# A change to a kernel

A Trainium2 kernel in raw Bass. Each change is traced through the code before it is run; then its result is given, and at the end why.

## The inputs

The reference program's inputs, by name, type and shape:

~~~text
x: float32 [16, 128, 256]
ctx_2048: float32 [16, 128, 256]
mask_BxS2_bk0: bool [16, 128]
g_xattn: float32 [2]
g_ffn: float32 [2]
L0_xattn_time_decay: float32 [256]
L0_xattn_time_first: float32 [256]
L0_ffn_SU_ug: float32 [256]
L0_ffn_SU_dp: float32 [1024]
L0_ffn_Wscale_ug: float32 [2048]
L0_ffn_Wscale_dp: float32 [256]
L0_ffn_W_up: float32 [1024, 256]
L0_ffn_W_gate: float32 [1024, 256]
L0_ffn_W_down: float32 [256, 1024]
L1_ffn_A: float32 [8, 64, 256]
L1_ffn_Bw: float32 [8, 256, 64]
L1_ffn_Wg: float32 [8, 256]
~~~

## The kernel

This version passes the check below. Parts that the changes do not touch are left out, as marked.

~~~python
import concourse.bass as bass
from concourse import mybir
from contextlib import ExitStack
B, T, D = 16, 128, 256
INTER = 1024
EXPERTS, RANK = 8, 64
P = 128
KH = D // P
GB = 2
GROUPS = B // GB
GW = GB * D
TW = GB * T
MI = INTER // P
ER = EXPERTS * RANK
ME = ER // P
PAIRS = MI // 2
LN_EPS = 1e-5
MASKED = -1e30 * D ** 0.5
SCALING = 4.0
PREP = 4 * KH
N_SCALE = 2.0 ** 6
W_SCALE = 2.0 ** 6
H_SCALE = 2.0 ** -26
# ... lines 24 to 27 left out
C_TD, C_U, C_SUG, C_SUD, C_WSG, C_WSU, C_G, C_WDP = 0, 2, 4, 6, 14, 22, 30, 34
VECS = C_WDP + D
STEPS = dict(
    wkv_dve="stats0 stats1 aggr0 aggr1 var shift scan_b ev1 den scan_a y0 rden0 rden1 y x1 "
            "stats0n stats1n aggr0n aggr1n varn shiftn",
# ... lines 33 to 35 left out
    ffn_pe="nT gate0 up0 gate1 up1 gate2 up2 gate3 up3 down",
    ffn_act="hi tanh0 tanh1 tanh2 tanh3 hhi0 hhi1 tanh4 tanh5 tanh6 tanh7 hhi2 hhi3",
# ... lines 38 to 41 left out
    att_dve="stats0 stats1 aggr0 aggr1 var shift rmax nbias valid rsum coef x3_0 x3_1 "
            "stats0n stats1n aggr0n aggr1n varn shiftn",
# ... lines 44 to 52 left out
def after(stage, step, g):
    return g * len(STEPS[stage]) + (STEPS[stage].index(step) + 1)
def flamingo_kernel(nc, x_tok, ctx_tok, ctx_chan, mask_row, vecs, w_up_t, w_gate_t, w_down_t,
# ... lines 56 to 64 left out
    with ctx:
# ... lines 66 to 72 left out
        vec = sb("vec", [P, VECS])
        had = sb("had", [P, 2 * P])
        ident = sb("ident", [P, P])
        ident_b = sb("ident_b", [P, P], bf16)
        raw_up = sb("raw_up", [P, KH, INTER])
        raw_gate = sb("raw_gate", [P, KH, INTER])
        raw_down = sb("raw_down", [P, MI, D])
        bfly = sb("bfly", [P, MI, D])
        w_down = raw_up[:, :, :].rearrange("p k (m d) -> p (k m) d", d=D)
        a_w = sb("a_w", [P, KH, ER])
        b_w = sb("b_w", [P, ME, D])
        wg_w = sb("wg_w", [P, KH, EXPERTS])
        up_h = [sb(f"up_h{k}", [P, KH, INTER], f16) for k in range(2)]
        gate_h = [sb(f"gate_h{k}", [P, KH, INTER], f16) for k in range(2)]
        down_h = [sb(f"down_h{k}", [P, MI, D], f16) for k in range(2)]
        a_h = [sb(f"a_h{k}", [P, KH, ER], f16) for k in range(2)]
        b_h = [sb(f"b_h{k}", [P, ME, D], f16) for k in range(2)]
        wg_h = [sb(f"wg_h{k}", [P, KH, EXPERTS], f16) for k in range(2)]
# ... lines 91 to 97 left out
        small = sb("small", [P, 40])
        expd, lam = small[:, 0:2], small[:, 2:4]
        neg_m, u_m = small[:, 4:6], small[:, 6:8]
        tg = small[:, 8:12]
        tg4 = small[:, 12:13]
        hwsg = small[:, 16:24]
        frow = small[:, 24:32]
        amax = sb("amax", [P, 6])
        gmax = sb("gmax", [P, 6])
        ginv = sb("ginv", [P, 6])
        sus = sb("sus", [P, 2, KH])
        wsc = sb("wsc", [P, 4])
        unsc = sb("unsc", [P, 3])
        wdp = sb("wdp", [P, D])
        neg_half = sb("neg_half", [P, GB])
        n1, n2, n3, n4 = (sb(f"n{k}", [P, GB, D]) for k in (1, 2, 3, 4))
# ... lines 114 to 133 left out
        h_h = [sb(f"h_h{k}", [P, MI, TW], f16) for k in range(2)]
# ... lines 135 to 146 left out
        hc, hm_f = (raw_gate[:, k, :].rearrange("p (m t) -> p m t", t=TW) for k in range(2))
        hm_h = [sb(f"hm_h{k}", [P, ME, TW], f16) for k in range(2)]
        tp_a = pb("tp_a")
        tp_b = pb("tp_b")
        gate_p = [pb("gate_p0"), pb("gate_p1")]
        up_p = [pb("up_p0"), pb("up_p1")]
        down_p = pb("down_p")
        mix_p = pb("mix_p")
        def sem(name):
            return ctx.enter_context(nc.semaphore(name))
        S = {k: sem(k) for k in STEPS}
        x0_in, vec_in, v0_in = sem("x0_in"), sem("vec_in"), sem("v0_in")
        consts_in = sem("consts_in")
        up_in, gate_in, down_in = sem("up_in"), sem("gate_in"), sem("down_in")
        rest_in = sem("rest_in")
        small_in = sem("small_in")
        setup_act, setup_dve, setup_pool = sem("setup_act"), sem("setup_dve"), sem("setup_pool")
        prep_pe, prep_evac = sem("prep_pe"), sem("prep_evac")
        prep_lo = sem("prep_lo")
        up_max, gate_max, down_max, moe_max = (sem(f"{k}_max") for k in ("up", "gate", "down", "moe"))
        up_all, gate_all, down_all, moe_all = (sem(f"{k}_all") for k in ("up", "gate", "down", "moe"))
        ug_scaled, down_scaled, moe_scaled = (sem(f"{k}_scaled") for k in ("ug", "down", "moe"))
        prep_down, down_f32 = sem("prep_down"), sem("down_f32")
        down_hi, down_lo, moe_hi, moe_lo = (sem(k) for k in ("down_hi", "down_lo", "moe_hi", "moe_lo"))
        bfly_done, small_ready = sem("bfly_done"), sem("small_ready")
        stored = sem("stored")
        scale_steps = sem("scale_steps")
        act_passed, dve_passed, pool_passed = sem("act_passed"), sem("dve_passed"), sem("pool_passed")
        block = ctx.enter_context(nc.Block())
        def pass_wait(eng, passed, g):
            if not isinstance(g, int):
                eng.sem_inc(passed, 1)
        def xg(g, b=None):
# ... lines 180 to 188 stand in the diff
            for i in (0, 1):
                run(i, **flags(i))
            with eng.Fori(2, GROUPS - 1) as i:
                run(i, **flags(2))
            for i in range(GROUPS - 1, GROUPS + 2):
                run(i, **flags(i))
        @block.sync
        def _(sp):
            sp.dma_start(x_all[:, 0:GW], x_tok[:, 0:GW]).then_inc(x0_in, 16)
            sp.dma_start(vec[:, :], vecs).then_inc(vec_in, 16)
            sp.dma_start(ident[:, :], ident_in).then_inc(consts_in, 16)
            sp.dma_start(v_all[:, 0:GW], ctx_chan[:, 0:GW]).then_inc(v0_in, 16)
            sp.dma_start(had[:, :], hadamard).then_inc(consts_in, 16)
            sp.dma_start(raw_up[:, :, :], w_up_t).then_inc(up_in, 16)
            sp.dma_start(raw_gate[:, :, :], w_gate_t).then_inc(gate_in, 16)
            sp.dma_start(raw_down[:, :, :], w_down_t).then_inc(down_in, 16)
            sp.dma_start(a_w[:, :, :], a_t).then_inc(small_in, 16)
            sp.dma_start(b_w[:, :, :], b_t).then_inc(small_in, 16)
            sp.dma_start(wg_w[:, :, :], wg_t).then_inc(small_in, 16)
# ... lines 208 to 213 left out
            def run(i, ffn, wkv, att, last):
# ... lines 215 to 221 left out
        def _(pool):
            pool.memset(neg_half[:, :], -0.5)
            pool.memset(ones[:, :], 1.0).then_inc(setup_pool, 1)
            def root(stage, src, k, g):
                pool.wait_ge(S[stage + "_dve"], after(stage + "_dve", src, g))
                nc.gpsimd.tensor_tensor(rstd[k][:, :], var[k][:, :], neg_half[:, :], ALU.pow)\
                    .then_inc(S[stage + "_pool"], 1)
            def wkv_weighted(g):
                pool.wait_ge(S["wkv_act"], after("wkv_act", "e2_1", g))
                pass_wait(pool, pool_passed, g)
                nc.gpsimd.tensor_tensor(ev2[:, :], e2[:, :], v_all[:, bass.ds(g * KH * TW, KH * TW)],
                                        ALU.mult).then_inc(S["wkv_pool"], 1)
# ... lines 234 to 238 left out
            def all_max(cols, ready, done):
                pool.wait_ge(ready, cols.stop - cols.start)
                nc.gpsimd.partition_all_reduce(gmax[:, cols], amax[:, cols], P, bass.bass_isa.ReduceOp.max)\
                    .then_inc(done, 1)
# ... lines 243 to 249 left out
            root("wkv", "var", 0, 0)
            all_max(slice(0, 1), up_max, up_all)
# ... lines 252 to 254 left out
            all_max(slice(1, 2), gate_max, gate_all)
# ... lines 256 to 260 left out
            root("wkv", "varn", 1, 0)
# ... lines 262 to 265 left out
            def setup_small():
                pool.wait_ge(small_in, 16 * 7)
                nc.gpsimd.tensor_scalar(mask_b[:, :], mask_u[:, :], -1.0, -MASKED, ALU.add, ALU.mult)\
                    .then_inc(small_ready, 1)
                nc.gpsimd.tensor_copy(ident_b[:, :], ident[:, :]).then_inc(small_ready, 1)
                nc.gpsimd.tensor_copy(expand[:, :], expand_f[:, :]).then_inc(small_ready, 1)
            def run(i, ffn, wkv, att, last):
                def low(p):
                    pool.wait_ge(S["ffn_act"], after("ffn_act", f"hhi{p}", i))
                    nc.gpsimd.tensor_tensor(h_h[1][:, 2 * p:2 * p + 2, :],
# ... lines 276 to 288 stand in the diff
                                            hm_h[0][:, 2 * j:2 * j + 2, :], ALU.subtract)\
                        .then_inc(S["moe_pool"], 1)
# ... lines 291 to 299 stand in the diff
                    wkv_numerator(i + 1)
                if ffn:
                    low(2)
                    low(3)
                if last:
                    mask_low(0)
# ... lines 306 to 316 stand in the diff
            def norm(stage, names, k, src, dst, g):
                act.wait_ge(S[stage + "_dve"], after(stage + "_dve", names, g))
                pass_wait(act, act_passed, g)
                for b in range(GB):
                    nc.scalar.activation(dst[:, b, :], src(b), ACT.Identity,
                                         bias=shift[k][:, b:b + 1], scale=rstd[k][:, b:b + 1])\
                        .then_inc(S[stage + "_act"], 1)
            def wkv_exps(g):
                act.wait_ge(S["wkv_pe"], after("wkv_pe", "nT", g))
                if not (isinstance(g, int) and g == 0):
# ... lines 327 to 333 left out
            nc.scalar.activation(expd, vec[:, C_TD:C_TD + 2], ACT.Exp).then_inc(setup_act, 1)
            nc.scalar.activation(tg, vec[:, C_G:C_G + 4], ACT.Tanh).then_inc(setup_act, 1)
            act.wait_ge(setup_act, 1)
            nc.scalar.activation(lam, expd, ACT.Exp, scale=-1.0).then_inc(setup_act, 1)
            act.wait_ge(x0_in, 16)
            norm("wkv", "shift", 0, lambda b: xg(0, b), n1, 0)
            act.wait_ge(setup_dve, 1)
            wkv_exps(0)
            def prep_hi(n):
# ... lines 343 to 359 stand in the diff
                    act.wait_ge(S["moe_pe"], after("moe_pe", f"h{j}", i - 1 - j))
                    nc.scalar.mul(hc[:, 2 * j:2 * j + 2, :],
                                  gate_p[j][:, :].rearrange("p (m t) -> p m t", m=2), M_SCALE)\
                        .then_inc(S["moe_act"], 1)
                def high(p):
                    act.wait_ge(S["ffn_dve"], after("ffn_dve", f"h{p}", i))
                    nc.scalar.copy(h_h[0][:, 2 * p:2 * p + 2, :],
                                   h_f[:, p % 2, :].rearrange("p (m t) -> p m t", m=2))\
                        .then_inc(S["ffn_act"], 1)
                def tanh(p):
# ... lines 370 to 372 left out
                    for m in (2 * p, 2 * p + 1):
                        c = slice(m % 2 * TW, (m % 2 + 1) * TW)
                        nc.scalar.activation(tanh_g[:, p % 2, c], gate_p[p % 2][:, c], ACT.Tanh,
                                             scale=hwsg[:, m:m + 1]).then_inc(S["ffn_act"], 1)
                if ffn:
                    act.wait_ge(S["ffn_pe"], after("ffn_pe", "nT", i))
                    nc.scalar.mul(n2h[0][:, :, :], tp_a[:, :].rearrange("p (k t) -> p k t", k=KH), N_SCALE)\
                        .then_inc(S["ffn_act"], 1)
                if last:
# ... lines 382 to 387 stand in the diff
                    norm("wkv", "shift", 0, lambda b: xg(i + 1, b), n1, i + 1)
                if att:
                    norm("att", "shift", 2, lambda b: xg(i - 1, b), n3, i - 1)
                if ffn:
# ... lines 392 to 397 stand in the diff
                    act.wait_ge(S["att_pe"], after("att_pe", "nT", i - 1))
                    copy("att", tp_b[:, :], n3T[:, :, :])
                if ffn:
                    high(1)
                    tanh(2)
                if first:
                    act.wait_ge(down_scaled, 1)
                    nc.scalar.activation(down_h[0][:, :, :], w_down[:, :, :], ACT.Copy,
                                         scale=wsc[:, 0:1]).then_inc(down_hi, 1)
                if att:
                    act.wait_ge(S["att_dve"], after("att_dve", "nbias", i - 1))
                    for b in range(GB):
                        nc.scalar.activation(prob[:, b, :], mix_p[:, b * T:(b + 1) * T], ACT.Exp,
                                             bias=nbias[:, b:b + 1], scale=D ** -0.5,
# ... lines 412 to 415 left out
                if att:
                    act.wait_ge(S["att_pe"], after("att_pe", "pT", i - 1))
                    copy("att", tp_b[:, 0:GB * T], probT[:, :, :])
# ... lines 419 to 426 left out
                if att:
                    norm("att", "shiftn", 3, lambda b: xg(i - 1, b), n4, i - 1)
                    act.wait_ge(S["moe_pe"], after("moe_pe", "nT", i - 1))
                    nc.scalar.mul(n4h[0][:, :, :], tp_b[:, :].rearrange("p (k t) -> p k t", k=KH), N_SCALE)\
                        .then_inc(S["moe_act"], 1)
                if wkv:
                    norm("wkv", "shiftn", 1, lambda b: xg(i + 1, b), n2, i + 1)
                if att:
                    act.wait_ge(S["moe_dve"], after("moe_dve", "diff", i - 1))
# ... lines 436 to 446 stand in the diff
            def moments(stage, k, g, suffix=""):
                name, s = stage + "_dve", S[stage + "_dve"]
                pass_wait(dve, dve_passed, g)
                for b in range(GB):
                    nc.vector.bn_stats(st[k][:, b, :], xg(g, b)).then_inc(s, 1)
                dve.wait_ge(s, after(name, "stats1" + suffix, g))
                pass_wait(dve, dve_passed, g)
# ... lines 454 to 457 left out
            def offsets(stage, k, g, suffix=""):
                dve.wait_ge(S[stage + "_pool"], after(stage + "_pool", "rstd" + suffix, g))
                nc.vector.scalar_tensor_tensor(shift[k][:, :], mv[k][:, :, 0], -1.0, rstd[k][:, :],
                                               ALU.mult, ALU.mult).then_inc(S[stage + "_dve"], 1)
            def wkv_sums(g):
# ... lines 463 to 465 left out
                nc.vector.tensor_tensor_scan(sum_b[:, 1:], decay[:, :], e1[:, :], 0.0,
                                             ALU.mult, ALU.add).then_inc(s, 1)
                pass_wait(dve, dve_passed, g)
                nc.vector.tensor_tensor(ev1[:, :], e1[:, :], vg, ALU.mult).then_inc(s, 1)
# ... lines 470 to 473 left out
                nc.vector.tensor_tensor_scan(sum_a[:, 1:], decay[:, :], ev1[:, :], 0.0,
                                             ALU.mult, ALU.add).then_inc(s, 1)
# ... lines 476 to 481 left out
            def wkv_quotient(g):
# ... lines 483 to 487 left out
                nc.vector.tensor_tensor(y3, num3, rden3, ALU.mult).then_inc(s, 1)
            def wkv_residual(g):
                s = S["wkv_dve"]
                dve.wait_ge(S["wkv_pe"], after("wkv_pe", "yT", g))
                dve.wait_ge(S["wkv_act"], after("wkv_act", "norm1", g))
                nc.vector.scalar_tensor_tensor(xg(g), tp_a[:, :], tg[:, 0:1], xg(g), ALU.mult, ALU.add)\
                    .then_inc(s, 1)
            def largest(col, w, done):
                nc.vector.tensor_reduce(amax[:, col:col + 1], w, AX.XY, ALU.max,
                                        apply_absolute_value=True).then_inc(done, 1)
            def inverse(cols, done, k):
                nc.vector.tensor_scalar(gmax[:, cols], gmax[:, cols], TINY, None, ALU.max).then_inc(done, 1)
                dve.wait_ge(done, k + 1)
                nc.vector.reciprocal(ginv[:, cols], gmax[:, cols]).then_inc(done, 1)
                dve.wait_ge(done, k + 2)
            def row_scales(w, ready):
                dve.wait_ge(ready, 1)
                inverse(slice(w, w + 1), scale_steps, 2 * w)
                nc.vector.tensor_scalar(sus[:, w, :], vec[:, C_SUG:C_SUG + KH], ginv[:, w:w + 1],
                                        W_SCALE * D ** -0.5, ALU.mult, ALU.mult).then_inc(ug_scaled, 1)
            def prep_low(n):
# ... lines 509 to 515 stand in the diff
            dve.wait_ge(x0_in, 16)
            moments("wkv", 0, 0)
            offsets("wkv", 0, 0)
            dve.wait_ge(vec_in, 16)
            nc.vector.memset(decay[:, :], 1.0)
            nc.vector.memset(sum_b[:, 0:1], 1.0)
            nc.vector.memset(sum_a[:, 0:1], 0.0)
            nc.vector.tensor_scalar(neg_m, vec[:, C_U:C_U + 2], 0.0, -1.0, ALU.max, ALU.mult)
            nc.vector.tensor_scalar(u_m, vec[:, C_U:C_U + 2], 0.0, None, ALU.min).then_inc(setup_dve, 1)
            dve.wait_ge(setup_act, 3)
            dve.wait_ge(setup_dve, 1)
            for k in range(KH):
                nc.vector.tensor_scalar(decay[:, k * TW:(k + 1) * TW], decay[:, k * TW:(k + 1) * TW],
                                        lam[:, k:k + 1], None, ALU.mult).then_inc(setup_dve, 1)
            dve.wait_ge(setup_dve, 3)
            nc.vector.memset(decay[:, :].rearrange("p (s t) -> p s t", t=T)[:, :, 0], 0.0)\
                .then_inc(setup_dve, 1)
            dve.wait_ge(setup_dve, 4)
            dve.wait_ge(up_in, 16)
            largest(0, raw_up[:, :, :], up_max)
# ... lines 536 to 583 stand in the diff
                    .then_inc(down_lo, 1)
            def measure_moe():
                dve.wait_ge(small_in, 16 * 7)
# ... lines 587 to 593 stand in the diff
                    nc.vector.tensor_scalar(wsc[:, n:n + 1], ginv[:, n + 2:n + 3], c, None, ALU.mult)
                nc.vector.tensor_scalar(unsc[:, 2:3], gmax[:, 5:6], 1 / (N_SCALE * L_SCALE), None, ALU.mult)
                nc.vector.tensor_tensor(unsc[:, 1:2], gmax[:, 3:4], gmax[:, 4:5], ALU.mult)\
                    .then_inc(moe_scaled, 1)
                dve.wait_ge(moe_scaled, 1)
# ... lines 599 to 604 stand in the diff
                                                   h[0][:, :, :], ALU.mult, ALU.subtract)\
                        .then_inc(moe_lo, 1)
                dve.wait_ge(setup_dve, 10)
            def run(i, ffn, wkv, att, last):
                def inner_z(p):
                    dve.wait_ge(S["ffn_act"], after("ffn_act", f"tanh{2 * p + 1}", i))
                    nc.vector.scalar_tensor_tensor(z_g[:, p % 2, :], tanh_g[:, p % 2, :], 1.0, gate_p[p % 2][:, :],
                                                   ALU.add, ALU.mult).then_inc(S["ffn_dve"], 1)
                def inner_h(p):
# ... lines 614 to 617 left out
                    nc.vector.scalar_tensor_tensor(h_f[:, p % 2, :], z_g[:, p % 2, :], H_SCALE, up_p[p % 2][:, :],
                                                   ALU.mult, ALU.mult).then_inc(S["ffn_dve"], 1)
                def inner(p):
                    inner_z(p)
                    inner_h(p)
                def low(dst, bank, stage):
                    dve.wait_ge(S[stage + "_act"], after(stage + "_act", "hi", i if stage == "ffn" else i - 1))
# ... lines 625 to 631 stand in the diff
                    dve.wait_ge(S["moe_pe"], after("moe_pe", f"mask{j}", g))
# ... lines 633 to 641 stand in the diff
                if att:
                    dve.wait_ge(S["ffn_dve"], after("ffn_dve", "x2", i - 1))
                    moments("att", 2, i - 1)
                if wkv:
                    offsets("wkv", 0, i + 1)
                if last:
                    masked(0)
                if att:
                    offsets("att", 2, i - 1)
                if ffn:
                    inner_z(0)
                if ffn:
# ... lines 654 to 667 stand in the diff
                    nc.vector.reduce_max(rmax, mix_p[:, 0:GB * T].rearrange("p (b t) -> p b t", b=GB),
                                         AX.X).then_inc(s, 1)
                    dve.wait_ge(s, after("att_dve", "rmax", g))
# ... lines 671 to 678 stand in the diff
                    dve.wait_ge(S["att_act"], after("att_act", "exp1", g))
# ... lines 680 to 689 stand in the diff
                    for b in range(GB):
                        nc.vector.scalar_tensor_tensor(xg(g, b), mix_p[:, b * D:(b + 1) * D],
                                                       acoef[:, b:b + 1], xg(g, b), ALU.mult, ALU.add)\
                            .then_inc(s, 1)
                    dve.wait_ge(s, after("att_dve", "x3_1", g))
                    moments("att", 3, g, "n")
                if wkv:
                    wkv_inverse(1, i + 1)
                if att:
# ... lines 699 to 704 stand in the diff
                                                   ALU.mult, ALU.add).then_inc(S["ffn_dve"], 1)
                if wkv:
                    wkv_residual(i + 1)
                    dve.wait_ge(S["wkv_dve"], after("wkv_dve", "x1", i + 1))
                    moments("wkv", 1, i + 1, "n")
                if att:
                    low(n4h, tp_b, "moe")
                if wkv:
                    offsets("wkv", 1, i + 1, "n")
                if last:
                    dve.wait_ge(S["out_pe"], after("out_pe", "y", i - 2))
                    for b in range(GB):
                        nc.vector.scalar_tensor_tensor(xg(i - 2, b), up_p[0][:, b * D:(b + 1) * D],
                                                       mcoef[:, b:b + 1], xg(i - 2, b), ALU.mult, ALU.add)\
                            .then_inc(S["out_dve"], 1)
                if att:
                    s, g = S["moe_dve"], i - 1
                    lg = mix_p[:, 0:GB * EXPERTS].rearrange("p (b e) -> p b e", b=GB)
# ... lines 723 to 729 left out
                    nc.vector.scalar_tensor_tensor(ranked[:, :, :], diff[:, :, :], 0.0, rk,
                                                   ALU.is_ge, ALU.mult).then_inc(s, 1)
# ... lines 732 to 734 left out
                    nc.vector.tensor_tensor(onehot[:, :, :], ranked[:, :, :],
                                            rtop.unsqueeze(2).broadcast_to([P, GB, EXPERTS]),
                                            ALU.is_equal).then_inc(s, 1)
                if att:
                    dve.wait_ge(S["moe_act"], after("moe_act", "exp", g))
                    nc.vector.reduce_sum(msum, pexp[:, :, :], AX.X).then_inc(s, 1)
                    dve.wait_ge(s, after("moe_dve", "rsum", g))
# ... lines 742 to 749 stand in the diff
            def to_channels(dst, src):
                for k in range(KH):
                    for b in range(GB):
                        c = k * TW + b * T
                        last = nc.tensor.transpose(dst[:, c:c + T], src[:, b, k * P:(k + 1) * P], ident[:, :])
                return last
            def y_to_tokens():
                for b in range(GB):
                    for k in range(KH):
                        last = nc.tensor.transpose(tp_a[:, b * D + k * P:b * D + (k + 1) * P],
                                                   y_t[:, k * TW + b * T:k * TW + (b + 1) * T], ident[:, :])
                return last
            def split_matmul(dst, lhs, rhs, first, last):
                for n, (a, b) in enumerate(((0, 0), (1, 0), (0, 1))):
                    o = nc.tensor.matmul(dst, lhs(a), rhs(b), start=first and n == 0, stop=last and n == 2)
                return o
            def prep(n):
                w, half, c = chunk(n)
                for k in range(KH):
                    sign = P if half and k else 0
                    last = nc.tensor.matmul(prep_bank[n][:, :], had[:, sign:sign + P],
                                            (raw_up, raw_gate)[w][:, k, c * 512:(c + 1) * 512],
                                            start=k == 0, stop=k == 1)
                last.then_inc(prep_pe, 1)
            pe.wait_ge(consts_in, 32)
# ... lines 775 to 798 stand in the diff
                def inner_product(w, p):
                    dst, weights, user = ((gate_p, gate_h, "z"), (up_p, up_h, "h"))[w]
                    if p >= 2:
                        pe.wait_ge(S["ffn_dve"], after("ffn_dve", f"{user}{p - 2}", i))
                    elif w == 0 and last:
                        pe.wait_ge(S["moe_act"], after("moe_act", f"hc{p}", i - 2))
                    for m in (2 * p, 2 * p + 1):
# ... lines 806 to 810 left out
                def ranks(j):
                    for m in (2 * j, 2 * j + 1):
                        for k in range(KH):
                            o = split_matmul(gate_p[j][:, m % 2 * TW:(m % 2 + 1) * TW],
                                             lambda a: a_h[a][:, k, m * P:(m + 1) * P],
# ... lines 816 to 823 left out
                def down(b):
                    for a, weights in ((0, (0, 1)), (1, (0,))):
                        for m in range(MI):
                            if b == 0 and m % 2 == 0:
                                p = m // 2
                                if a == 0:
                                    pe.wait_ge(S["ffn_act"], after("ffn_act", f"hhi{p}", i))
                                else:
                                    pe.wait_ge(S["ffn_pool"], after("ffn_pool", f"hlo{p}", i))
                            for w in weights:
                                o = nc.tensor.matmul(down_p[:, b * D:(b + 1) * D],
# ... lines 835 to 841 stand in the diff
                    to_channels(tp_a, n2).then_inc(S["ffn_pe"], 1)
                if last:
                    e = i - 2
                    ranks(1)
                    pe.wait_ge(S["moe_dve"], after("moe_dve", "onehot", e))
                    for b in range(GB):
                        o = nc.tensor.transpose(tp_b[0:EXPERTS, b * T // 2:(b + 1) * T // 2].bitcast(bf16),
                                                onehot[:, b, :], ident_b[:, :])
# ... lines 850 to 856 stand in the diff
                    pe.wait_ge(S["moe_act"], after("moe_act", "ohT", e))
                    mask(0, mix_p)
# ... lines 859 to 864 stand in the diff
                    to_channels(tp_a, n1).then_inc(S["wkv_pe"], 1)
                if ffn:
                    inner_product(1, 1)
# ... lines 868 to 877 stand in the diff
                    to_channels(tp_b, n3).then_inc(S["att_pe"], 1)
                if ffn:
                    inner_product(0, 2)
                    inner_product(1, 2)
                if att:
                    pe.wait_ge(S["att_act"], after("att_act", "nT", g))
                    for b in range(GB):
                        for k in range(KH):
                            nc.tensor.matmul(mix_p[:, b * T:(b + 1) * T], n3T[:, k, b * T:(b + 1) * T],
                                             v_all[:, bass.ds(g * GW + k * TW + b * T, T)],
                                             start=k == 0, stop=False)
                        o = nc.tensor.matmul(mix_p[:, b * T:(b + 1) * T], ones[:, :],
# ... lines 890 to 894 left out
                if att:
                    pe.wait_ge(S["att_act"], after("att_act", "exp1", g))
                    for b in range(GB):
                        o = nc.tensor.transpose(tp_b[:, b * T:(b + 1) * T], prob[:, b, :], ident[:, :])
# ... lines 899 to 901 left out
                if att:
                    pe.wait_ge(S["att_act"], after("att_act", "pT", g))
                    for b in range(GB):
                        o = nc.tensor.matmul(mix_p[:, b * D:(b + 1) * D], probT[:, b, :],
                                             c_all[:, bass.ds(g * GW + b * D, D)], start=True, stop=True)
                    o.then_inc(S["att_pe"], 1)
                if ffn:
                    if first:
                        pe.wait_ge(down_lo, 1)
                    down(0)
                    down(1).then_inc(S["ffn_pe"], 1)
                if wkv:
# ... lines 914 to 919 stand in the diff
                    pe.wait_ge(S["moe_pool"], after("moe_pool", "mlo1", e))
                    for b in range(GB):
                        for m in range(ME):
                            o = split_matmul(up_p[0][:, b * D:(b + 1) * D],
                                             lambda a: hm_h[a][:, m, b * T:(b + 1) * T],
                                             lambda a: b_h[a][:, m, :], m == 0, m == ME - 1)
                    o.then_inc(S["out_pe"], 1)
                if att:
                    pe.wait_ge(S["moe_dve"], after("moe_dve", "lo", g))
                    for b in range(GB):
                        for k in range(KH):
                            o = split_matmul(mix_p[:, b * EXPERTS:(b + 1) * EXPERTS],
                                             lambda a: n4h[a][:, k, b * T:(b + 1) * T],
                                             lambda a: wg_h[a][:, k, :], k == 0, k == KH - 1)
# ... lines 934 to 936 left out
def kernel(x, ctx_2048, mask_BxS2_bk0, g_xattn, g_ffn, L0_xattn_time_decay, L0_xattn_time_first,
# ... lines 938 to 950 left out
    vecs = np.concatenate([
        cols(L0_xattn_time_decay), cols(L0_xattn_time_first), cols(L0_ffn_SU_ug), cols(L0_ffn_SU_dp),
        cols(wug[INTER:]), cols(wug[:INTER]), np.broadcast_to(gates, (P, 4)),
        np.broadcast_to(np.asarray(L0_ffn_Wscale_dp), (P, D))], axis=1)
    had = np.ones((1, 1), np.float32)
    while had.shape[0] < P:
        had = np.block([[had, had], [had, -had]])
    arrays = {
        "x_tok": c(x.transpose(1, 0, 2)).reshape(P, B * D),
        "ctx_tok": c(ctx.transpose(1, 0, 2)).reshape(P, B * D),
# ... lines 961 to 966 left out
        "a_t": chunks(np.asarray(L1_ffn_A).reshape(ER, D).T),
        "b_t": chunks(np.asarray(L1_ffn_Bw).transpose(0, 2, 1).reshape(ER, D)),
        "wg_t": chunks(np.asarray(L1_ffn_Wg).T),
        "hadamard": np.concatenate([had, -had], axis=1).astype(np.float32),
# ... lines 971 to 977 left out
    out = nc.dram_tensor("out_tok", (P, B * D), mybir.dt.float32, kind="ExternalOutput").ap()
# ... lines 979 to 981 left out
    return c(np.asarray(got).reshape(T, B, D).transpose(1, 0, 2))
~~~

## The check

Each version is built for the chip and then run in the instruction-level simulator with its race detector on. The run must end, and the outputs must be finite and agree with the reference within bounds. A version can fail by a data race, a semaphore race, a deadlock, NaN or inf, wrong values, a read of memory that it has not written, or a refusal by the build. The simulator fills memory that was never written with NaN and refuses most reads of bytes that still belong to an earlier tile.

## Change 1, to the kernel above

~~~diff
--- before.py
+++ after.py
@@ -180,9 +180,13 @@
             if b is None:
                 return x_all[:, bass.ds(g * GW, GW)]
             return x_all[:, bass.ds(g * GW + b * D, D)]
-        prep_bank = [gate_p[0], gate_p[1], up_p[0], up_p[1], down_p, mix_p, tp_b, gate_p[0]]
+        prep_bank = [gate_p[0], gate_p[1], up_p[0], up_p[1], down_p, mix_p, tp_b, gate_p[1]]
+        down_bank = [tp_b, mix_p, down_p, tp_b]
+        by_arrival = [0, 1, 4, 5, 2, 3, 6, 7]
         def chunk(n):
             return n // 2 % 2, n % 2, n // 4
+        def arrived(n):
+            return by_arrival.index(n) + 1
         def pipeline(eng, run):
             def flags(i):
                 return dict(ffn=i < GROUPS, wkv=i + 1 < GROUPS, att=1 <= i <= GROUPS, last=i >= 2)
@@ -276,13 +280,11 @@
                                             h_f[:, p % 2, :].rearrange("p (m t) -> p m t", m=2),
                                             h_h[0][:, 2 * p:2 * p + 2, :], ALU.subtract)\
                         .then_inc(S["ffn_pool"], 1)
-                first = isinstance(i, int) and i == 0
+                first, second = (isinstance(i, int) and i == n for n in (0, 1))
                 if wkv:
                     root("wkv", "var", 0, i + 1)
                 if att:
                     root("att", "var", 2, i - 1)
-                if first:
-                    all_max(slice(2, 3), down_max, down_all)
                 def mask_low(j):
                     pool.wait_ge(S["moe_act"], after("moe_act", f"mhi{j}", i - 2))
                     nc.gpsimd.tensor_tensor(hm_h[1][:, 2 * j:2 * j + 2, :], hm_f[:, 2 * j:2 * j + 2, :],
@@ -291,9 +293,12 @@
                 if ffn:
                     low(0)
                 if first:
+                    setup_small()
                     pool.wait_ge(rest_in, 32)
                 if wkv:
                     wkv_weighted(i + 1)
+                if first:
+                    all_max(slice(2, 3), down_max, down_all)
                 if ffn:
                     low(1)
                 if wkv:
@@ -306,11 +311,10 @@
                     mask_low(1)
                 if att:
                     root("att", "varn", 3, i - 1)
+                if wkv:
+                    root("wkv", "varn", 1, i + 1)
                 if first:
                     all_max(slice(3, 6), moe_max, moe_all)
-                    setup_small()
-                if wkv:
-                    root("wkv", "varn", 1, i + 1)
             pipeline(pool, run)
         @block.scalar
         def _(act):
@@ -343,17 +347,17 @@
                 w, half, c = chunk(n)
                 if n in (0, 2):
                     act.wait_ge(ug_scaled, w + 1)
-                act.wait_ge(prep_pe, n + 1)
+                act.wait_ge(prep_pe, arrived(n))
                 nc.scalar.activation((up_h, gate_h)[w][0][:, half, c * 512:(c + 1) * 512],
                                      prep_bank[n][:, :], ACT.Copy, scale=sus[:, w, half:half + 1])\
                     .then_inc(prep_evac, 1)
-            for n in range(5):
+            for n in by_arrival[:6]:
                 prep_hi(n)
             norm("wkv", "shiftn", 1, lambda b: xg(0, b), n2, 0)
-            for n in range(5, PREP):
+            for n in by_arrival[6:]:
                 prep_hi(n)
             def run(i, ffn, wkv, att, last):
-                first = isinstance(i, int) and i == 0
+                first, second = (isinstance(i, int) and i == n for n in (0, 1))
                 def copy(stage, src, dst):
                     nc.scalar.copy(dst, src).then_inc(S[stage + "_act"], 1)
                 def ranks(j):
@@ -382,6 +386,8 @@
                     ranks(1)
                     act.wait_ge(S["moe_pe"], after("moe_pe", "ohT", i - 2))
                     copy("moe", tp_b[0:EXPERTS, 0:GB * T // 2].bitcast(bf16), onehotT[:, :, :])
+                if first:
+                    act.wait_ge(setup_dve, 5)
                 if ffn:
                     tanh(0)
                 if wkv:
@@ -392,6 +398,11 @@
                     tanh(1)
                 if wkv:
                     wkv_exps(i + 1)
+                if second:
+                    act.wait_ge(moe_scaled, 1)
+                    for n, (w, h) in enumerate(((a_w, a_h), (b_w, b_h), (wg_w, wg_h))):
+                        nc.scalar.activation(h[0][:, :, :], w[:, :, :], ACT.Copy,
+                                             scale=wsc[:, n + 1:n + 2]).then_inc(moe_hi, 1)
                 if ffn:
                     high(0)
                 if att:
@@ -436,11 +447,6 @@
                     nc.scalar.activation(pexp[:, :, :], diff[:, :, :], ACT.Exp, scale=unsc[:, 2:3])\
                         .then_inc(S["moe_act"], 1)
                     ranks(0)
-                if first:
-                    act.wait_ge(moe_scaled, 1)
-                    for n, (w, h) in enumerate(((a_w, a_h), (b_w, b_h), (wg_w, wg_h))):
-                        nc.scalar.activation(h[0][:, :, :], w[:, :, :], ACT.Copy,
-                                             scale=wsc[:, n + 1:n + 2]).then_inc(moe_hi, 1)
             pipeline(act, run)
         @block.vector
         def _(dve):
@@ -509,7 +515,7 @@
                 w, half, c = chunk(n)
                 dst = (up_h, gate_h)[w]
                 cc = slice(c * 512, (c + 1) * 512)
-                dve.wait_ge(prep_evac, n + 1)
+                dve.wait_ge(prep_evac, arrived(n))
                 nc.vector.scalar_tensor_tensor(dst[1][:, half, cc], prep_bank[n][:, :],
                                                sus[:, w, half:half + 1], dst[0][:, half, cc],
                                                ALU.mult, ALU.subtract).then_inc(prep_lo, 1)
@@ -536,48 +542,50 @@
             dve.wait_ge(v0_in, 16)
             wkv_sums(0)
             row_scales(0, up_all)
-            dve.wait_ge(gate_in, 16)
-            largest(1, raw_gate[:, :, :], gate_max)
-            prep_low(0)
-            prep_low(1)
             wkv_inverse(0, 0)
             wkv_inverse(1, 0)
             wkv_quotient(0)
+            dve.wait_ge(gate_in, 16)
+            largest(1, raw_gate[:, :, :], gate_max)
+            wkv_residual(0)
             row_scales(1, gate_all)
-            nc.vector.tensor_scalar(hwsg, vec[:, C_WSG:C_WSG + MI], gmax[:, 1:2],
-                                    0.5 / (N_SCALE * W_SCALE), ALU.mult, ALU.mult).then_inc(setup_dve, 1)
-            nc.vector.tensor_scalar(frow, vec[:, C_SUD:C_SUD + MI], gmax[:, 0:1],
-                                    1.0 / (N_SCALE * W_SCALE * H_SCALE), ALU.mult, ALU.mult)\
-                .then_inc(setup_dve, 1)
-            nc.vector.tensor_scalar(wdp[:, :], vec[:, C_WDP:C_WDP + D], tg[:, 2:3], INTER ** -0.5,
-                                    ALU.mult, ALU.mult).then_inc(setup_dve, 1)
-            wkv_residual(0)
             dve.wait_ge(S["wkv_dve"], after("wkv_dve", "x1", 0))
             moments("wkv", 1, 0, "n")
+            prep_low(0)
+            prep_low(1)
             offsets("wkv", 1, 0, "n")
-            dve.wait_ge(setup_dve, 7)
-            nc.vector.tensor_tensor(frow, frow, hwsg, ALU.mult).then_inc(setup_dve, 1)
-            for n in range(2, PREP):
-                prep_low(n)
-            dve.wait_ge(setup_dve, 8)
-            nc.vector.tensor_tensor(frow, frow, vec[:, C_WSU:C_WSU + MI], ALU.mult).then_inc(setup_dve, 1)
-            dve.wait_ge(setup_dve, 9)
+            prep_low(2)
+            prep_low(3)
+            def setup_scales():
+                nc.vector.tensor_scalar(hwsg, vec[:, C_WSG:C_WSG + MI], gmax[:, 1:2],
+                                        0.5 / (N_SCALE * W_SCALE), ALU.mult, ALU.mult).then_inc(setup_dve, 1)
+                nc.vector.tensor_scalar(frow, vec[:, C_SUD:C_SUD + MI], gmax[:, 0:1],
+                                        1.0 / (N_SCALE * W_SCALE * H_SCALE), ALU.mult, ALU.mult)\
+                    .then_inc(setup_dve, 1)
+                nc.vector.tensor_scalar(wdp[:, :], vec[:, C_WDP:C_WDP + D], tg[:, 2:3], INTER ** -0.5,
+                                        ALU.mult, ALU.mult).then_inc(setup_dve, 1)
+                dve.wait_ge(setup_dve, 7)
+                nc.vector.tensor_tensor(frow, frow, hwsg, ALU.mult).then_inc(setup_dve, 1)
+                dve.wait_ge(setup_dve, 8)
+                nc.vector.tensor_tensor(frow, frow, vec[:, C_WSU:C_WSU + MI], ALU.mult).then_inc(setup_dve, 1)
+                dve.wait_ge(setup_dve, 9)
             def scale_down():
                 for j in range(4):
                     dve.wait_ge(prep_down, j + 1)
                     for k in (2 * j, 2 * j + 1):
                         nc.vector.scalar_tensor_tensor(w_down[:, k, :],
-                                                       (tp_b, mix_p)[j % 2][:, k % 2 * D:(k % 2 + 1) * D],
+                                                       down_bank[j][:, k % 2 * D:(k % 2 + 1) * D],
                                                        frow[:, k:k + 1], wdp[:, :], ALU.mult, ALU.mult)\
                             .then_inc(down_f32, 1)
                 dve.wait_ge(down_f32, MI)
                 largest(2, w_down[:, :, :], down_max)
-            def halve_down():
+            def down_factors():
                 dve.wait_ge(down_all, 1)
                 inverse(slice(2, 3), scale_steps, 4)
                 nc.vector.tensor_scalar(wsc[:, 0:1], ginv[:, 2:3], L_SCALE, None, ALU.mult)
                 nc.vector.tensor_scalar(unsc[:, 0:1], gmax[:, 2:3], 1 / L_SCALE, None, ALU.mult)\
                     .then_inc(down_scaled, 1)
+            def down_low():
                 dve.wait_ge(down_hi, 1)
                 nc.vector.scalar_tensor_tensor(down_h[1][:, :, :], w_down[:, :, :], wsc[:, 0:1],
                                                down_h[0][:, :, :], ALU.mult, ALU.subtract)\
@@ -587,7 +595,7 @@
                 for col, w in ((3, a_w), (4, b_w), (5, wg_w)):
                     nc.vector.tensor_reduce(amax[:, col:col + 1], w[:, :, :], AX.XY, ALU.max,
                                             apply_absolute_value=True).then_inc(moe_max, 1)
-            def halve_moe():
+            def moe_factors():
                 dve.wait_ge(moe_all, 1)
                 inverse(slice(3, 6), scale_steps, 6)
                 for n, c in ((1, A_SCALE), (2, L_SCALE), (3, L_SCALE)):
@@ -599,6 +607,7 @@
                 nc.vector.tensor_scalar(tg4, tg[:, 3:4], unsc[:, 1:2],
                                         SCALING / (N_SCALE * A_SCALE * M_SCALE * L_SCALE),
                                         ALU.mult, ALU.mult).then_inc(setup_dve, 1)
+            def moe_low_halves():
                 for n, (w, h) in enumerate(((a_w, a_h), (b_w, b_h), (wg_w, wg_h))):
                     dve.wait_ge(moe_hi, n + 1)
                     nc.vector.scalar_tensor_tensor(h[1][:, :, :], w[:, :, :], wsc[:, n + 1:n + 2],
@@ -625,7 +634,7 @@
                     nc.vector.scalar_tensor_tensor(dst[1][:, :, :], bank[:, :].rearrange("p (k t) -> p k t", k=KH),
                                                    N_SCALE, dst[0][:, :, :], ALU.mult, ALU.subtract)\
                         .then_inc(S[stage + "_dve"], 1)
-                first = isinstance(i, int) and i == 0
+                first, second = (isinstance(i, int) and i == n for n in (0, 1))
                 def masked(j):
                     g, bank = i - 2, (mix_p, tp_b)[j]
                     dve.wait_ge(S["moe_act"], after("moe_act", f"hc{j}", g))
@@ -633,9 +642,13 @@
                     nc.vector.tensor_tensor(hm_f[:, 2 * j:2 * j + 2, :], hc[:, 2 * j:2 * j + 2, :],
                                             bank[:, :].rearrange("p (m t) -> p m t", m=2),
                                             ALU.mult).then_inc(S["moe_dve"], 1)
+                if first:
+                    setup_scales()
                 if ffn:
                     low(n2h, tp_a, "ffn")
                 if first:
+                    for n in range(4, PREP):
+                        prep_low(n)
                     dve.wait_ge(rest_in, 32)
                 if wkv:
                     moments("wkv", 0, i + 1)
@@ -654,14 +667,17 @@
                     inner_h(0)
                 if last:
                     masked(1)
+                if second:
+                    moe_factors()
                 if ffn:
                     inner(1)
+                if first:
+                    scale_down()
                 if wkv:
                     wkv_sums(i + 1)
-                if wkv:
                     wkv_inverse(0, i + 1)
                 if first:
-                    scale_down()
+                    down_factors()
                 if att:
                     s, g = S["att_dve"], i - 1
                     dve.wait_ge(S["att_pe"], after("att_pe", "scores", g))
@@ -671,8 +687,6 @@
                     nc.vector.tensor_scalar(nbias, rmax, -(D ** -0.5), None, ALU.mult).then_inc(s, 1)
                     nc.vector.tensor_scalar(valid, rmax, MASKED / 2, tg[:, 1:2], ALU.is_gt, ALU.mult)\
                         .then_inc(s, 1)
-                if first:
-                    halve_down()
                 if ffn:
                     inner(2)
                 if att:
@@ -680,10 +694,12 @@
                     nc.vector.reciprocal(rsum, psum_row).then_inc(s, 1)
                     dve.wait_ge(s, after("att_dve", "rsum", g))
                     nc.vector.tensor_tensor(acoef, rsum, valid, ALU.mult).then_inc(s, 1)
+                if first:
+                    down_low()
+                if second:
+                    moe_low_halves()
                 if ffn:
                     inner(3)
-                if first:
-                    measure_moe()
                 if att:
                     dve.wait_ge(S["att_pe"], after("att_pe", "pv", g))
                     dve.wait_ge(s, after("att_dve", "coef", g))
@@ -699,6 +715,8 @@
                     offsets("att", 3, g, "n")
                 if wkv:
                     wkv_quotient(i + 1)
+                if first:
+                    measure_moe()
                 if ffn:
                     dve.wait_ge(S["ffn_pe"], after("ffn_pe", "down", i))
                     nc.vector.scalar_tensor_tensor(xg(i), down_p[:, :], unsc[:, 0:1], xg(i),
@@ -742,8 +760,6 @@
                     nc.vector.reciprocal(mrinv, msum).then_inc(s, 1)
                     dve.wait_ge(s, after("moe_dve", "rinv", g))
                     nc.vector.tensor_scalar(mcoef, mrinv, tg4, None, ALU.mult).then_inc(s, 1)
-                if first:
-                    halve_moe()
             pipeline(dve, run)
         @block.tensor
         def _(pe):
@@ -775,24 +791,23 @@
             pe.wait_ge(S["wkv_act"], after("wkv_act", "norm1", 0))
             to_channels(tp_a, n1).then_inc(S["wkv_pe"], 1)
             pe.wait_ge(up_in, 16)
-            prep(0)
-            prep(1)
+            for n in by_arrival[:4]:
+                prep(n)
             pe.wait_ge(gate_in, 16)
-            for n in range(2, 5):
-                prep(n)
+            prep(by_arrival[4])
             pe.wait_ge(S["wkv_act"], after("wkv_act", "e2_1", 0))
             pe.wait_ge(S["wkv_dve"], after("wkv_dve", "y", 0))
             y_to_tokens().then_inc(S["wkv_pe"], 1)
-            prep(5)
-            prep(6)
-            pe.wait_ge(prep_lo, 1)
-            prep(7)
+            prep(by_arrival[5])
+            prep(by_arrival[6])
+            pe.wait_ge(prep_lo, 2)
+            prep(by_arrival[7])
             def transform_down():
                 pe.wait_ge(bfly_done, 6)
                 for j in range(4):
-                    if j >= 2:
-                        pe.wait_ge(down_f32, 2 * (j - 1))
-                    o = nc.tensor.matmul((tp_b, mix_p)[j % 2][:, :], had[:, 0:P],
+                    if j == 3:
+                        pe.wait_ge(down_f32, 2)
+                    o = nc.tensor.matmul(down_bank[j][:, :], had[:, 0:P],
                                          bfly[:, 2 * j:2 * j + 2, :], start=True, stop=True)
                     o.then_inc(prep_down, 1)
             def run(i, ffn, wkv, att, last):
@@ -835,7 +850,7 @@
                                                      h_h[a][:, m, b * T:(b + 1) * T], down_h[w][:, m, :],
                                                      start=a == w == m == 0, stop=a == 1 and m == MI - 1)
                     return o
-                first = isinstance(i, int) and i == 0
+                first, second = (isinstance(i, int) and i == n for n in (0, 1))
                 g = i - 1
                 if ffn:
                     pe.wait_ge(S["wkv_act"], after("wkv_act", "norm1n", i))
@@ -850,7 +865,7 @@
                     o.then_inc(S["moe_pe"], 1)
                 if ffn:
                     if first:
-                        pe.wait_ge(prep_lo, PREP)
+                        pe.wait_ge(prep_lo, 4)
                     pe.wait_ge(S["ffn_dve"], after("ffn_dve", "lo", i))
                     inner_product(0, 0)
                 if last:
@@ -859,6 +874,8 @@
                     mask(1, tp_b)
                 if ffn:
                     inner_product(1, 0)
+                    if first:
+                        pe.wait_ge(prep_lo, PREP)
                     inner_product(0, 1)
                 if wkv:
                     pe.wait_ge(S["wkv_act"], after("wkv_act", "norm1", i + 1))
@@ -868,10 +885,9 @@
                 if first:
                     transform_down()
                 if att:
-                    if isinstance(i, int) and i == 1:
+                    if second:
                         pe.wait_ge(small_ready, 3)
                         pe.wait_ge(small_in, 16 * 7)
-                        pe.wait_ge(moe_lo, 3)
                     pe.wait_ge(S["att_act"], after("att_act", "norm1", g))
                     if last:
                         pe.wait_ge(S["moe_dve"], after("moe_dve", "hm1", e))
@@ -914,6 +930,8 @@
                     pe.wait_ge(S["wkv_dve"], after("wkv_dve", "y", i + 1))
                     y_to_tokens().then_inc(S["wkv_pe"], 1)
                 if att:
+                    if second:
+                        pe.wait_ge(moe_lo, 3)
                     pe.wait_ge(S["att_act"], after("att_act", "norm1n", g))
                     to_channels(tp_b, n4).then_inc(S["moe_pe"], 1)
                 if last:
~~~

### Trace

1. Hunks in order.
 - Names: `prep_bank[7]` becomes `gate_p[1]`; `down_bank`, `by_arrival` and `arrived` are new.
 - Pool: `all_max(slice(2, 3))` moves behind `wkv_weighted`; `setup_small` moves up; wkv `varn` goes before the moe `all_max`.
 - ACT: `prep_hi` waits on `arrived(n)` and runs in arrival order; `setup_dve` 5 is awaited before `tanh(0)`; the `moe_hi` copies move to i=1.
 - DVE setup: `prep_low` waits on `arrived(n)`; `wkv_inverse`/`wkv_quotient(0)` precede `largest(1)`; `wkv_residual(0)` precedes `row_scales(1)`; `setup_scales` is deferred; the down and moe work is split.
 - DVE run: `setup_scales`, `prep_low(4..7)`, `scale_down`, `down_factors`, `down_low`, `measure_moe` at i=0; `moe_factors`, `moe_low_halves` at i=1.
 - PE: prep order, `prep_lo` waits 2, 4, 8, the three-bank down transform, `moe_lo` wait later.

2. Prep numbering. The order is 0,1,4,5,2,3,6,7. `chunk` gives w=0 for 0,1,4,5 and w=1 for 2,3,6,7. PE runs four up chunks after `up_in`, then prep(2), y_to_tokens, prep(3), prep(6), prep(7). `prep_pe` therefore reaches `arrived(n)` exactly when chunk n is done: n=4 at 3, n=2 at 5, n=7 at 8. ACT evacuates in the same order, so `prep_evac >= arrived(n)` means chunk n is evacuated. `if n in (0, 2)` still guards the first chunk of each w: 4 and 5 follow 0, and 3 follows 2.

3. Do prep banks collide? The first seven chunks use gate_p0, gate_p1, down_p, mix_p, up_p0, up_p1, tp_b, all distinct. prep(7) reuses gate_p1, last read by `prep_low(1)`. DVE's low order is 0,1,2,3,4..7, so `pe.wait_ge(prep_lo, 2)` covers it, and that low half itself waited for ACT's read.

4. Is `prep_lo` 4 enough for `inner_product(0, 0)` and `(1, 0)`? They use m=0,1, columns 0..255, inside c=0. That needs gate chunks 2,3 and up chunks 0,1, which are the first four lows. The banks written are gate_p0 (chunk 0 read) and up_p0 (chunk 2 read). The later writers fill c=1 columns 512..1023, disjoint bytes. `inner_product(0, 1)` writes gate_p1, which held chunk 7; `prep_lo >= PREP` stands in front. Closed.

5. `hwsg` is now written in run 0, after `prep_lo` 4 can be met. Could `tanh(0)` read it early? `setup_dve` is 1 after `u_m`, 3 after the two decay scalings, 4 after the memset, 5 after `hwsg`. ACT's wait for 5 covers the write. The `frow` product waits for 7, the next for 8, and 9 is awaited before `scale_down` reads `frow` and `wdp`. `tg4` gives 10, matched by `dve.wait_ge(setup_dve, 10)`.

6. DVE setup for a cycle. `wkv_residual(0)` needs yT. PE reaches it after prep 0,1,4,5 into free banks, `gate_in`, prep(2), e2_1 and y. ACT produces e2_1 before any `prep_hi`, and y comes from `wkv_quotient(0)` just before. `row_scales(1)` then releases `ug_scaled` 2, and only after that does ACT need chunk 2. `prep_low(0)`, `(1)` need only `ug_scaled` 1. ACT's norm of n2 needs shiftn, which DVE issues before `prep_low(2)`. That closes.

7. `wkv_quotient(0)` now precedes `largest(1)`, which feeds Pool's `gate_max` wait. If the quotient needs Pool's numerator and Pool forms it behind `all_max(slice(1, 2), ...)`, the two would wait on each other. Pool's lines 252 to 254, between the two maxima, and 256 to 260, after the second, are left out, as is the wait inside `wkv_quotient`. The printed lines show no such cycle; this stays a risk.

8. Run 0 down path. PE reaches `transform_down` after `inner_product(1, 1)`. `down_bank` is tp_b, mix_p, down_p, tp_b; these held chunks 6, 5, 4, all read once `prep_lo` is 8. j=3 reuses tp_b, whose j=0 readers are w_down k=0,1, so `down_f32` 2 is right. `down(0)` rewrites down_p only after `down_lo`, which follows all eight `down_f32`. `w_down` aliases raw_up; every up prep precedes `prep_down` on PE, whose matmuls complete in order by the Trainium skill's page on TensorE.

9. Does Pool's late down maximum hang? Pool must pass `low(0)` (hhi0), `setup_small` (DMAs only), `rest_in` and `wkv_weighted(1)` (e2_1). ACT issues tanh(0), norm, tanh(1), exps(1), high(0), none needing `down_all`; h0 and the group-1 shift come before `scale_down` on DVE. DVE's `scale_down` needs PE, which needs norm1 of group 1, also earlier on ACT. `wkv_sums(1)` and `wkv_inverse(0, 1)` stood before `scale_down` in the passing code while Pool sat in front of weighted(1) waiting for `down_max`, so they cannot depend on weighted(1). Then `down_factors` passes.

10. ACT waits `down_scaled` after high(1) and tanh(2); high(1) needs h1 from `inner(1)`, before `down_factors`. DVE's `inner(2)` needs tanh5, issued before that wait. `down_low` needs `down_hi`, next on ACT. hlo1 comes from Pool right after the down maximum. `down_low` reads `wsc` after ACT's copy, which itself waited on `down_scaled`.

11. Moe path. `measure_moe` gives `moe_max` 3. Pool first does wkv `varn` for group 1, which DVE supplies in run 0 without `moe_all`, then the maximum. In run 1 DVE's `moe_factors` follows `inner_h(0)` and needs only `moe_all`. ACT waits `moe_scaled` after wkv_exps(2) and before high(0). What DVE needs ahead of `moe_factors` (hi, tanh0, tanh1) is issued by ACT before that wait. `moe_low_halves` waits `moe_hi` 1..3, issued by then. `scale_steps` runs 1..2, 3..4, 5..6, 7..8, matching k=0,2,4,6.

12. Are the moe halves ready for PE? At i=1 PE waits `moe_lo` 3 before n4 goes to tp_b; the router matmul with `wg_h` follows it, and the printed PE `ranks(1)` runs only from i=2. DVE's lows need no later PE step, so there is no cycle. `tg4` is written before `mcoef` reads it.

13. Weighing. Counts, banks and aliases agree. The riskiest new access is the early `inner_product(0, 0)` beside unfinished preps, closed by `pe.wait_ge(prep_lo, 4)` and the c=0 columns; for `hwsg` it is `act.wait_ge(setup_dve, 5)`. The remaining doubt is the unseen Pool order of step 7. The forecast is a pass.

Verdict before the run: it passes the check (chance of passing: 82 in 100).

### Result

The version passed the check.

## Why change 1 passed

A near version failed with a data race:

~~~text
RaceCondition: Single-core race (core 0)
READ(small) without proper synchronization with prior op WRITE(small) which is DVE instruction #47, but this READ is only synchronized with DVE instructions through #42.
Prior Instruction I-769 : DVE TensorScalarPtr out=[dt.float32@small_set+16:[[40, 128], [1, 8]]] in=[dt.float32@vec_set+14:[[290, 128], [1, 8]], dt.float32@gmax_set+1:[[6, 128], [1, 1]], 0.0001220703125] op0=AluOpType.mult reverse0=False op1=AluOpType.mult reverse1=False apply_transpose=False is_tensor_scalar_addr=False is_scalar_tensor_tensor=False is_tensor_tensor_scan=False negate_second_output=False  update:S[setup_dve]++1
[cut]
~~~

From that version to this one:

~~~diff
--- before.py
+++ after.py
@@ -387,4 +387,6 @@
                     act.wait_ge(S["moe_pe"], after("moe_pe", "ohT", i - 2))
                     copy("moe", tp_b[0:EXPERTS, 0:GB * T // 2].bitcast(bf16), onehotT[:, :, :])
+                if first:
+                    act.wait_ge(setup_dve, 5)
                 if ffn:
                     tanh(0)
@@ -641,4 +643,6 @@
                                             bank[:, :].rearrange("p (m t) -> p m t", m=2),
                                             ALU.mult).then_inc(S["moe_dve"], 1)
+                if first:
+                    setup_scales()
                 if ffn:
                     low(n2h, tp_a, "ffn")
@@ -646,5 +650,4 @@
                     for n in range(4, PREP):
                         prep_low(n)
-                    setup_scales()
                     dve.wait_ge(rest_in, 32)
                 if wkv:
~~~

The place most easily broken is the scale column `hwsg`, columns 16 to 23 of `small`. The change moves its write out of the DVE setup into `setup_scales()`, issued at the start of run 0, while ACT reads it in `tanh(0)` as `scale=hwsg[:, m:m + 1]`.

One line that keeps it right is `act.wait_ge(setup_dve, 5)`. The increments are 1 after `u_m`, 3 after the two decay scalings, 4 after the memset, and 5 on the `hwsg` write itself, so the wait covers exactly that write.

The near version has no such wait and calls `setup_scales()` after `prep_low(n)` for 4 to 7. Its message names the write: a DVE TensorScalarPtr with output `small_set+16`, input `vec_set+14` and factor 0.0001220703125, which is 0.5 / (64 · 64), the `hwsg` instruction, DVE #47. The reader is ordered only through DVE #42. The reader's own line is cut; likely it is ACT's `tanh(0)`. In the near version's order `low(n2h, tp_a, "ffn")` would be #42 and the four late lows #43 to #46, which puts `hwsg` fifth after that low, so ordering through PE's `lo` wait stops at #42 and does not reach it. The repair also moves `setup_scales()` ahead of that low, so the pass alone does not separate the wait from the move.

The rule, from the code and the message: a read on another engine needs a semaphore wait that covers the write.

On a chip. No chip run of this version is shown, and a pass in the simulator leaves that open.

The trace in hindsight. The forecast was right. Step 5 decided it: its count of `setup_dve` (1, 3, 4, 5, then 7, 8, 9, 10) recounts correctly, and it names the wait that the near version, which raced on this column, lacks. Step 13 names `act.wait_ge(setup_dve, 5)` again, though it ranks the early `inner_product(0, 0)` first; that one is closed by `prep_lo` 4 and the c=0 columns.



Step 7 rested on left-out lines of Pool and `wkv_quotient`; the pass settles that doubt, since no deadlock arose. Step 9 argued partly from the old order for unseen waits. Step 12 speaks only of the printed `ranks(1)`.

To carry over. When a setup write is moved later on one engine, list its readers on every other engine and check that each waits, directly or through a third engine, on a count that includes the moved write's own increment or that of a later compute instruction or drain on the writing engine; a wait reached through a third engine covers only what that engine waited for.
